# A change to a kernel

A Trainium2 kernel in raw Bass for eight cores. Each change is traced through the code before it is run; then its result is given, and at the end why.

## The inputs

From the reference program:

~~~python
kernel_name = 'mk_xattn_seq_d2_seqx_r8_12c2cf'
~~~

The reference program's inputs, by name, type and shape, before any split over the cores:

~~~text
x: float32 [8, 256, 256]
ctx_2048: float32 [8, 64, 256]
mask_BxS2_ik0: int32 [8, 64]
L0_xattn_ln1_scale: float32 [256]
L0_xattn_ln1_offset: float32 [256]
L0_xattn_wq1: float32 [256, 2048]
L0_xattn_bq1: float32 [2048]
L0_xattn_wk1: float32 [256, 2048]
L0_xattn_bk1: float32 [2048]
L0_xattn_wv1: float32 [256, 2048]
L0_xattn_bv1: float32 [2048]
L0_xattn_wo1: float32 [2048, 256]
L0_xattn_bo1: float32 [256]
L0_xattn_bias_k1: float32 [1, 1, 16, 128]
L0_xattn_bias_v1: float32 [1, 1, 16, 128]
L0_xattn_ln2_scale: float32 [256]
L0_xattn_ln2_offset: float32 [256]
L0_xattn_wq2: float32 [256, 2048]
L0_xattn_bq2: float32 [2048]
L0_xattn_wk2: float32 [256, 2048]
L0_xattn_bk2: float32 [2048]
L0_xattn_wv2: float32 [256, 2048]
L0_xattn_bv2: float32 [2048]
L0_xattn_wo2: float32 [2048, 256]
L0_xattn_bo2: float32 [256]
L0_xattn_bias_k2: float32 [1, 1, 16, 128]
L0_xattn_bias_v2: float32 [1, 1, 16, 128]
L0_xattn_ln_mlp_scale: float32 [256]
L0_xattn_ln_mlp_offset: float32 [256]
L0_xattn_w_fc1: float32 [256, 1024]
L0_xattn_b_fc1: float32 [1024]
L0_xattn_w_fc2: float32 [1024, 256]
L0_xattn_b_fc2: float32 [256]
L1_xattn_q_w: float32 [256, 256]
L1_xattn_q_b: float32 [256]
L1_xattn_kv_w: float32 [256, 512]
L1_xattn_kv_b: float32 [512]
L1_xattn_out_w: float32 [256, 256]
L1_xattn_out_b: float32 [256]
L1_xattn_postnorm_w: float32 [256]
L1_xattn_mlp_w1: float32 [256, 1024]
L1_xattn_mlp_b1: float32 [1024]
L1_xattn_mlp_w2: float32 [1024, 256]
L1_xattn_mlp_b2: float32 [256]
~~~

## The kernel

This version passes the check below. Parts that the changes do not touch are left out, as marked.

~~~python
from contextlib import ExitStack
from concourse import mybir
F32 = mybir.dt.float32
F32R = mybir.dt.float32r
BF16 = mybir.dt.bfloat16
I32 = mybir.dt.int32
ALU = mybir.AluOpType
ACT = mybir.ActivationFunctionType
AX = mybir.AxisListType
P = 128
B, Q, T, D = 8, 256, 64, 256
H, K = 16, 128
LAYERS = 2
DC = D // P
QT = Q // P
T1 = T + 1
GH = 4
NG = H // GH
G = LAYERS * NG
GW = GH * DC * P
KINDS = ("k", "v", "q", "o")
SLOTS = 4
GC = GH * T1
PAIRS = GH // 2
F = 4 * D
FC = F // P
H1, DH = 16, 16
HH = H1 // DC
PAIRS_1 = H1 // 2
PM = PAIRS_1 // DC
N1 = Q + T
LAT_1 = (0, N1 + T)
NR = Q + 2 * T
NORMS = 4
LN_EPS, RMS_EPS = 1e-5, 1e-6
MASKED = -1e30
PRODUCTS = [(0, 0), (0, 1), (1, 0)]
PAIR_ROWS = 2 * DH
ROWS = len(PRODUCTS) * PAIR_ROWS
ROW_MASK = ROWS
ROW_MAX = ROWS + 1
SINGLE = slice(ROWS, P)
KV, FOLD, LOG, VWB, TURN, AV = 0, 1, 3, 5, 6, 7
FC1, FC2 = 1, (0, 6)
CB = 5
QB, KB, VB = (7, 6), (0, 1), 4
LATB = (4, 5)
QS = (4, 6)
KS = ((2, 6), (4, 6))
MAXB, SECOND, CTXB, OUTB = 0, 4, 6, 7
TURN_MAX = (2, 3)
TURN_PV, TURN_ATTN = 2, 3
OUTB_LAST, YB, FREE = 1, (0, 7), 5
WARM_BANK = (KV, FREE)
TURNS = [("kv", 0), ("h", 0), ("kv", 1), ("kv", 2), ("p", 0), ("kv", 3), ("p", 1), ("kv", 4), ("p", 2), ("p", 3), ("kv", 5),
         ("h", 1), ("kv", 6), ("p", 4), ("p", 5), ("p", 7), ("h", 2)]
FC1_PASSES = [(0, 0), (1, 0), (0, 1)]
AHEAD, EARLY = 4, 2
LAG = 3
VALUES_BETWEEN = {5: (0, 0), 6: (0, 2), 7: (1, 0)}
VALUES_AFTER = {5: (0, 1), 7: (1, 1)}
WARM_UP = 10
WARM_NORM, WARM_TURN = (5, 8), 5
CONSTS = {}
_at = 0
for _name, _width in (("bk", LAYERS * H), ("bv", LAYERS * H), ("biask", LAYERS * H), ("biasv", LAYERS * H),
                      ("bq", LAYERS * H), ("norm", NORMS * 2 * DC), ("b1", 2 * FC), ("qb", DC), ("kb", DC), ("head", 2)):
    CONSTS[_name] = (_at, _at + _width)
    _at += _width
NCONST = _at
ROWS_BC = ("b2_0", "b2_1", "vb", "ob")
L1W = ("q", "k", "v", "o")
def build_program(nc, a, out):
    with ExitStack() as ctx:
        def sb(name, shape, dt=F32, c=ctx):
            return c.enter_context(nc.sbuf_tensor(name, shape, dt))
        sems = {}
        def sem(name):
            if name not in sems:
                sems[name] = ctx.enter_context(nc.semaphore(name))
            return sems[name]
        def wait(eng, name, value):
            if value > 0:
                eng.wait_ge(sem(name), value)
        ps = ctx.enter_context(nc.psum_tensor("ps", [P, 8, 512], F32))
        x_sb = sb("x_sb", [P, QT, D])
        ctxT = sb("ctxT", [P, DC, T])
        ident = sb("ident", [P, P])
        ones = sb("ones", [P, P])
        mhalf = sb("mhalf", [P, 1])
        consts = sb("consts", [P, NCONST])
        rows_bc = sb("rows_bc", [P, len(ROWS_BC), D])
        stats = sb("stats", [P, QT, 6])
        meanvar = sb("meanvar", [P, QT, 2])
        vareps = sb("vareps", [P, QT, 1])
        rstd = sb("rstd", [P, QT, 1])
        meansq = sb("meansq", [P, QT, 1])
        z_sb = sb("z_sb", [P, QT, D])
        hT = sb("hT", [P, DC, Q])
        hT_hi = sb("hT_hi", [P, DC, Q], F32R)
        hT_lo = sb("hT_lo", [P, DC, Q], F32R)
        ones_r = sb("ones_r", [P, P], F32R)
        warm = sb("warm", [P, 512], BF16)
        warm_act = sb("warm_act", [P, 1])
        mask_i = sb("mask_i", [P, T], I32)
        mask_f = sb("mask_f", [P, T])
        mask_g = sb("mask_g", [P, T])
        l1w = sb("l1w", [P, len(L1W), DC, D])
        mlp0 = ExitStack()
        w_hi0 = sb("w_hi0", [P, 2 * FC * D], F32R, c=mlp0)
        w_lo0 = sb("w_lo0", [P, 2 * FC * D], F32R, c=mlp0)
        mlp0.close()
        q_all = sb("q_all", [P, DC, Q])
        q_hi = sb("q_hi", [P, DC, Q], F32R)
        q_lo = sb("q_lo", [P, DC, Q], F32R)
        latT = sb("latT", [P, DC, Q])
        k_all = sb("k_all", [P, DC, Q])
        k_hi = sb("k_hi", [P, DC, NR], F32R)
        k_lo = sb("k_lo", [P, DC, NR], F32R)
        vlat = sb("vlat", [P, QT, H1, 2, DH])
        mx1 = sb("mx1", [P, QT, PAIRS_1, P - ROWS])
        attn = sb("attn", [P, DC, QT, P])
        aT = sb("aT", [P, DC, Q])
        squares = sb("squares", [P, QT, D])
        out_sb = sb("out_sb", [P, QT, D])
        ring_s = ExitStack()
        ring_0 = sb("ring_0", [P, len(KINDS), GW], c=ring_s)
        ring_s.close()
        Qst = sb("Qst", [P, PAIRS_1, Q], F32R)
        stacker = sb("stacker", [P, 4, PM, P], F32R)
        ring_1 = sb("ring_1", [P, len(KINDS), GW])
        ring_2x = ExitStack()
        ring_2 = sb("ring_2", [P, len(KINDS), GW], c=ring_2x)
        ring_3 = sb("ring_3", [P, len(KINDS), GW], c=ring_2x)
        ring_2x.close()
        w_hi1 = sb("w_hi1", [P, 2 * FC * D], F32R)
        w_lo1 = sb("w_lo1", [P, 2 * FC * D], F32R)
        ring = (ring_0, ring_1, ring_2, ring_3)
        part1 = ExitStack()
        bvd = sb("bvd", [P, LAYERS * H], c=part1)
        kT = sb("kT", [P, LAYERS * H, T1], c=part1)
        vT = sb("vT", [P, LAYERS * H, T], c=part1)
        kv_raw = sb("kv_raw", [P, 2, 2 * GH * T], c=part1)
        bqk = sb("bqk", [P, 2, GC], c=part1)
        bqk_hi = sb("bqk_hi", [P, NG, GC], F32R, c=part1)
        bqk_lo = sb("bqk_lo", [P, NG, GC], F32R, c=part1)
        WK_hi = sb("WK_hi", [P, NG, DC, GC], F32R, c=part1)
        WK_lo = sb("WK_lo", [P, NG, DC, GC], F32R, c=part1)
        VW_hi = sb("VW_hi", [P, NG, PAIRS, D], F32R, c=part1)
        VW_lo = sb("VW_lo", [P, NG, PAIRS, D], F32R, c=part1)
# ... lines 151 to 155 left out
        p_sb = sb("p_sb", [P, 2, QT, GC], c=part1)
        pn = sb("pn", [P, 2, QT, GH * T], c=part1)
        pT_hi = sb("pT_hi", [P, 2, PAIRS, Q], F32R, c=part1)
        pT_lo = sb("pT_lo", [P, 2, PAIRS, Q], F32R, c=part1)
        part1.close()
        part2 = ExitStack()
        xb = sb("xb", [P, QT, D], c=part2)
        lat = sb("lat", [P, QT, D], c=part2)
        hidden = ExitStack()
        gT = sb("gT", [P, FC, Q], c=hidden)
        gT_hi = sb("gT_hi", [P, FC, Q], F32R, c=hidden)
        gT_lo = sb("gT_lo", [P, FC, Q], F32R, c=hidden)
        hidden.close()
        plat = sb("plat", [P, 2, 2, 2 * QT + 1, Q], c=part2)
        pv_raw = sb("pv_raw", [P, NG, Q], c=part2)
        Kst = sb("Kst", [P, PAIRS_1, 2, N1], F32R, c=part2)
        single = sb("single", [P, 2, N1], c=part2)
        vctx = sb("vctx", [P, H1, 2, DH], c=part2)
        kctx = sb("kctx", [P, DC, T], c=part2)
        rsum = sb("rsum", [P, DC, QT, HH], c=part2)
        part2.close()
        block = ctx.enter_context(nc.Block())
        def out_bank(g):
            return OUTB if g < NG - 1 else OUTB_LAST
        def heads_at(e):
            return slice((1 - e) * T, (1 - e) * T + N1)
        def const(name, lo=0, hi=None):
            first, end = CONSTS[name]
            return consts[:, first + lo:(end if hi is None else first + hi)]
        def heads_of(g):
            return slice(g * GH, (g + 1) * GH)
        def wring(g, kind):
            return ring[g % SLOTS][:, KINDS.index(kind), :]
        def kv_bank(g):
            return TURN if g < G - 1 else KV
        def p_bank(g):
            return KV if g == G - 2 else TURN
        def w_of(g, kind, h, c, lo=0, hi=P):
            at = (h * DC + c) * P
            return wring(g, kind)[:, at + lo:at + hi]
        def w_in(eng, g, kind):
            eng.wait_ge(sem(f"w{kind}_in{g % SLOTS}"), 16 * (g // SLOTS + 1))
        w_full = [ring[n][:].rearrange("p k w -> p (k w)") for n in range(2)]
        w_hi = [w_hi0[:], w_hi1[:]]
        w_lo = [w_lo0[:], w_lo1[:]]
        def fc1_w(w, m, f):
            return w[:, m * F + f * P:m * F + (f + 1) * P]
        def fc2_w(w, f):
            return w[:, DC * F + f * D:DC * F + (f + 1) * D]
        W_PART = tuple(slice(i * FC * D // 2, (i + 1) * FC * D // 2) for i in range(4))
        W_HALF = (slice(0, DC * F), slice(DC * F, DC * F + FC * D))
        x_dram = a["x"].rearrange("(t p) d -> p t d", p=P)
        out_dram = out.rearrange("(t p) d -> p t d", p=P)
        def by_head(t):
            return t.rearrange("p t (h k) -> p t h k", k=T1)
        log_banks = ps[:, LOG:LOG + QT, 0:GC]
        fold_banks = ps[:, FOLD:FOLD + DC, 0:GC]
        @block.sync
        def _(sp):
            def group_loads(g, kinds):
                used = {"k": "kv_mm", "v": "kv_mm", "q": "kfold_mm", "o": "vfold_mm"}
                for kind in kinds:
                    wait(sp, used[kind], g - SLOTS + 1)
                    if kind == "o":
                        wait(sp, "bvw_done", g - SLOTS + 1)
                    sp.dma_start(wring(g, kind), a["wgroups"][g, KINDS.index(kind)]
                                 ).then_inc(sem(f"w{kind}_in{g % SLOTS}"), 16)
# ... lines 223 to 235 left out
            def mlp_loads(n):
                sp.wait_ge(sem("kfold_mm"), SLOTS + n + 1)
                sp.wait_ge(sem("bvw_done"), SLOTS + n + 1)
                sp.wait_ge(sem("vfold_mm"), SLOTS + n + 1)
                for half in range(2):
                    sp.dma_start(w_full[n][:, W_HALF[half]], a["wmlp"][n][:, W_HALF[half]]
                                 ).then_inc(sem(f"mlpw_in{n}{half}"), 16)
# ... lines 243 to 250 left out
            sp.wait_ge(sem("out_done"), 16 * QT)
        @block.gpsimd
        def _(pool):
            nc.gpsimd.memset(warm[:], 1.0).then_inc(sem("warm_done"), 1)
            nc.gpsimd.memset(ident[:], 0.0).then_inc(sem("ident_zero"), 1)
            nc.gpsimd.memset(rowc[:], 0.0).then_inc(sem("rowc_zero"), 1)
            nc.gpsimd.memset(ones_r[:].bitcast(F32), 1.0)
            nc.gpsimd.memset(mhalf[:], -0.5)
            nc.gpsimd.memset(ones[:], 1.0).then_inc(sem("pool_const"), 1)
            pool.wait_ge(sem("ident_zero"), 1)
            nc.gpsimd.affine_select(out=ident[:], in_=ident[:], compare_op=ALU.not_equal, fill=1.0, base=0,
                                    pattern=[[-1, P]], channel_multiplier=1).then_inc(sem("ident_done"), 1)
            pool.wait_ge(sem("const_in"), 16)
            nc.gpsimd.tensor_copy(kT[:, :, T], const("biask")).then_inc(sem("bias_cols"), 1)
            def root(n):
                pool.wait_ge(sem("vareps_done"), n + 1)
                nc.gpsimd.tensor_tensor(rstd[:], vareps[:], mhalf[:].unsqueeze(1).broadcast_to([P, QT, 1]), ALU.pow
                                        ).then_inc(sem("rstd_done"), 1)
            def low_weights(n, halves):
                for half in halves:
                    pool.wait_ge(sem("w_hi_done"), 4 * n + 2 * half + 2)
                    wait(pool, f"w_lo_done{n}", half)
                    nc.gpsimd.tensor_tensor(w_lo[n][:, W_HALF[half]], w_full[n][:, W_HALF[half]],
                                            w_hi[n][:, W_HALF[half]].bitcast(F32), ALU.subtract
                                            ).then_inc(sem(f"w_lo_done{n}"), 1)
            def query_bias(g):
                pool.wait_ge(sem("kT_done"), g + 1)
                pool.wait_ge(sem("bias_cols"), 1)
                wait(pool, "bqkl_done", g - 1)
                nc.gpsimd.tensor_tensor(bqk[:, g % 2].rearrange("p (h t) -> p h t", t=T1), kT[:, heads_of(g), :],
                                        const("bq", g * GH, (g + 1) * GH).unsqueeze(2).broadcast_to([P, GH, T1]), ALU.mult
                                        ).then_inc(sem("bqk_done"), 1)
                pool.wait_ge(sem("bqkh_done"), g + 1)
                nc.gpsimd.tensor_tensor(bqk_lo[:, g % NG], bqk[:, g % 2], bqk_hi[:, g % NG].bitcast(F32), ALU.subtract
                                        ).then_inc(sem("bqkl_done"), 1)
            def row_constant(g):
                w_in(pool, g, "o")
                wait(pool, "rowc_done", GH * g)
                nc.gpsimd.tensor_tensor(bvw[:], wring(g, "o").rearrange("p (h d) -> p h d", d=D),
                                        const("biasv", g * GH, (g + 1) * GH).unsqueeze(2).broadcast_to([P, GH, D]), ALU.mult
                                        ).then_inc(sem("bvw_done"), 1)
                pool.wait_ge(sem("bvw_done"), g + 1)
                for h in range(GH):
                    wait(pool, "rowc_done", GH * g + h)
                    nc.gpsimd.tensor_tensor(rowc[:, g // NG], rowc[:, g // NG], bvw[:, h], ALU.add
                                            ).then_inc(sem("rowc_done"), 1)
            pool.wait_ge(sem("pool_const"), 1)
# ... lines 298 to 308 left out
            pool.wait_ge(sem("av_mm"), G)
            pool.wait_ge(sem("rstd_done"), LAYERS + 1)
            pool.wait_ge(sem("ident_done"), 1)
            for e in range(2):
                wait(pool, "single_rows", e)
                nc.gpsimd.tensor_copy(single[SINGLE, e, :], ident[SINGLE, ROW_MAX + e:ROW_MAX + e + 1].broadcast_to([P - ROWS, N1])
                                      ).then_inc(sem("single_rows"), 1)
            pool.wait_ge(sem("mask_done"), 1)
            pool.wait_ge(sem("single_rows"), 2)
            row = slice(ROW_MASK, ROW_MASK + 1)
            nc.gpsimd.tensor_copy(single[row].rearrange("p e n -> p (e n)")[:, Q:Q + 2 * T].rearrange("p (e t) -> p e t", t=T),
                                  mask_g[row].unsqueeze(1).broadcast_to([1, 2, T])
                                  ).then_inc(sem("single_rows"), 1)
            pool.wait_ge(sem("single_rows"), 3)
            nc.gpsimd.memset(vctx[:], 0.0).then_inc(sem("vctx_ones"), 1)
            pool.wait_ge(sem("vctx_ones"), 1)
            for e in range(2):
                nc.gpsimd.memset(vctx[e * T:(e + 1) * T, e::2, 1, :], 1.0).then_inc(sem("vctx_ones"), 1)
            pool.wait_ge(sem("vctx_ones"), 3)
            pool.wait_ge(sem("w_lo_v_done"), 2)
            nc.gpsimd.memset(stacker[:].bitcast(F32), 0.0).then_inc(sem("stacker_done"), 1)
            pool.wait_ge(sem("stacker_done"), 1)
            for j, halves in enumerate(PRODUCTS):
                for side, half in enumerate(halves):
                    nc.gpsimd.tensor_copy(stacker[:, 2 * side + half, :, j * PAIR_ROWS:(j + 1) * PAIR_ROWS],
                                          ident[:].rearrange("p (i r) -> p i r", r=PAIR_ROWS)).then_inc(sem("stacker_done"), 1)
            pool.wait_ge(sem("fc2_mm"), QT)
            nc.gpsimd.memset(mx1[:], 0.0).then_inc(sem("mx_zero"), 1)
            pool.wait_ge(sem("mx_zero"), 1)
            nc.gpsimd.memset(mx1[:, :, :, 0:1], -1.0).then_inc(sem("mx_zero"), 1)
            pool.wait_ge(sem("mx_zero"), 2)
            nc.gpsimd.memset(vlat[:, :, :, 1, :], 1.0).then_inc(sem("vlat_ones"), 1)
            pool.wait_ge(sem("vlat_ones"), 1)
            for m in range(DC):
                nc.gpsimd.tensor_copy(Qst[SINGLE, m * PM:(m + 1) * PM, :].rearrange("p i q -> p (i q)"),
                                      ident[SINGLE, ROW_MASK:ROW_MASK + 1].broadcast_to([P - ROWS, PM * Q])
                                      ).then_inc(sem("q_single"), 1)
                pool.wait_ge(sem("q_single"), m + 1)
                if m == 0:
                    for full, high, low, name in ((k_all[:, 1, :], k_hi[:, 1, T:T + Q], k_lo[:, 1, T:T + Q], "k"),
                                                  (q_all[:, 1, :], q_hi[:, 1, :], q_lo[:, 1, :], "q")):
                        pool.wait_ge(sem(f"{name}_all"), DC)
                        nc.gpsimd.tensor_copy(high, full).then_inc(sem(f"{name}1_hi"), 1)
                        pool.wait_ge(sem(f"{name}1_hi"), 1)
                        nc.gpsimd.tensor_tensor(low, full, high.bitcast(F32), ALU.subtract).then_inc(sem(f"{name}1_lo"), 1)
                        pool.wait_ge(sem(f"{name}1_lo"), 1)
            low_weights(1, (0, 1))
            root(3)
        @block.tensor
        def _(pe):
            def mm(o, w, r, start=True, stop=True, **k):
                return pe.matmul(o, w, r, start=start, stop=stop, **k)
            def turn_bank_free(kind, i):
                at = TURNS.index((kind, i))
                if at:
                    before, n = TURNS[at - 1]
                    name, each = {"h": ("hT_done", DC), "kv": ("vT_done", 1), "p": ("ptl_done", 1)}[before]
                    pe.wait_ge(sem(name), each * (n + 1))
            def A(g):
                wait(pe, "kvraw_done", g)
                for n, kind in enumerate("kv"):
                    w_in(pe, g, kind)
                    w = wring(g, kind).rearrange("p (i e c k) -> p i e c k", i=PAIRS, e=2, c=DC)
                    for c in range(DC):
                        for e in range(2):
                            ins = mm(ps[T * e:T * e + T, KV, n * GH * T:(n + 1) * GH * T].rearrange("p (i k) -> p i k", k=K),
                                     ctxT[:, c, :], w[:, :, e, c, :], c == 0, c == DC - 1)
                ins.then_inc(sem("kv_mm"), 1)
            def Tkv(g):
                pe.wait_ge(sem("kvraw_done"), g + 1)
                if kv_bank(g) == TURN:
                    turn_bank_free("kv", g)
                for i in range(2 * PAIRS):
                    ins = pe.transpose(ps[:, kv_bank(g), i * P:(i + 1) * P], kv_raw[:, g % 2, i * P:(i + 1) * P], ident[:])
                ins.then_inc(sem("kvt_mm"), 1)
            def Bk(g):
                w_in(pe, g, "q")
                pe.wait_ge(sem("kT_done"), g + 1)
                wait(pe, "wkl_done", g)
                for h in range(GH):
                    for m in range(DC):
                        ins = mm(ps[:, FOLD + m, h * T1:(h + 1) * T1], w_of(g, "q", h, m), kT[:, g * GH + h, :])
                ins.then_inc(sem("kfold_mm"), 1)
            def C(g):
                w_in(pe, g, "o")
                pe.wait_ge(sem("vT_done"), g + 1)
                wait(pe, "vwl_done", g)
                for j in range(PAIRS):
                    for e in range(2):
                        h = 2 * j + e
                        ins = mm(ps[T * e:T * e + T, VWB, j * D:(j + 1) * D], vT[:, g * GH + h, :],
                                 wring(g, "o")[:, h * D:(h + 1) * D])
                ins.then_inc(sem("vfold_mm"), 1)
            def E(g):
# ... lines 403 to 406 left out
                for qt in range(QT):
                    rows = slice(qt * P, (qt + 1) * P)
                    for n, w in enumerate((WK_hi, WK_lo)):
                        for m in range(DC):
                            mm(ps[:, LOG + qt, 0:GC], hT_hi[:, m, rows], w[:, g % NG, m, :], n == 0 and m == 0, False)
                    for b in (bqk_hi, bqk_lo):
                        mm(ps[:, LOG + qt, 0:GC], ones_r[:], b[:, g % NG, :], False, False)
                    pe.wait_ge(sem("hTl_done"), DC * (g // NG + 1))
                    for m in range(DC):
                        ins = mm(ps[:, LOG + qt, 0:GC], hT_lo[:, m, rows], WK_hi[:, g % NG, m, :], False, m == DC - 1)
                ins.then_inc(sem("logit_mm"), 1)
            def Ft(g):
                pe.wait_ge(sem("pn_done"), g + 1)
                if p_bank(g) == TURN:
                    turn_bank_free("p", g)
                else:
                    pe.wait_ge(sem("vT_done"), G)
                for j in range(PAIRS):
                    for qt in range(QT):
                        ins = pe.transpose(ps[:, p_bank(g), j * Q + qt * P:j * Q + (qt + 1) * P],
                                           pn[:, g % 2, qt, j * P:(j + 1) * P], ident[:])
                ins.then_inc(sem("p_mm"), 1)
            def Gv(g):
                pe.wait_ge(sem("ptl_done"), g + 1)
                pe.wait_ge(sem("vwl_done"), g + 1)
                if g == NG:
                    pe.wait_ge(sem("z_done"), 2 * QT)
                for qt in range(QT):
                    rows = slice(qt * P, (qt + 1) * P)
                    for j in range(PAIRS):
                        for n, (p, w) in enumerate(((pT_hi, VW_hi), (pT_lo, VW_hi), (pT_hi, VW_lo))):
                            ins = mm(ps[:, AV, qt * D:(qt + 1) * D], p[:, g % 2, j, rows], w[:, g % NG, j, :],
                                     False, g % NG == NG - 1 and (j, n) == (PAIRS - 1, 2), skip_group_check=True)
                ins.then_inc(sem("av_mm"), 1)
            def X():
                pe.wait_ge(sem("x_in"), 16)
                for qt in range(QT):
                    mm(ps[:, AV, qt * D:(qt + 1) * D], ident[:], x_sb[:, qt, :], qt == 0, False, skip_group_check=True)
            def R(layer):
                pe.wait_ge(sem("rowc_done"), GH * NG * (layer + 1))
                for qt in range(QT):
                    mm(ps[:, AV, qt * D:(qt + 1) * D], ones[:], rowc[:, layer], False, False, skip_group_check=True)
            def turn_norm(n):
                if n < NORMS - 1:
                    turn_bank_free("h", n)
                else:
                    pe.wait_ge(sem("pctx_done"), PAIRS_1)
                for qt in range(QT):
                    pe.wait_ge(sem("z_done"), QT * n + qt + 1)
                    for m in range(DC):
                        ins = pe.transpose(ps[:, TURN, m * Q + qt * P:m * Q + (qt + 1) * P], z_sb[:, qt, m * P:(m + 1) * P],
                                           ident[:])
                ins.then_inc(sem("h_mm"), 1)
            def keep_warm(count, bank):
                for _ in range(count):
                    mm(ps[:, bank, :], warm[:, 0:P], warm[:])
            pe.wait_ge(sem("warm_done"), 1)
            keep_warm(WARM_UP, LOG)
# ... lines 465 to 478 left out
            def mlp(n):
# ... lines 480 to 482 left out
                def fc1(f, m, passes):
# ... lines 484 to 492 left out
                    for w, h in passes:
                        ins = mm(ps[:, FC1 + f % 4, 0:Q], fc1_w((w_hi, w_lo)[w][n], m, f), (hT_hi, hT_lo)[h][:, m, :],
                                 m == 0 and (w, h) == FC1_PASSES[0], m == DC - 1 and (w, h) == FC1_PASSES[-1])
                    if m == DC - 1 and (w, h) == FC1_PASSES[-1]:
                        ins.then_inc(sem("fc1_mm"), 1)
                def fc2(f):
# ... lines 499 to 505 left out
                    for qt in range(QT):
                        rows = slice(qt * P, (qt + 1) * P)
                        for j, (g, w) in enumerate(((gT_hi, w_hi), (gT_lo, w_hi), (gT_hi, w_lo))):
                            ins = mm(ps[:, FC2[qt], 0:D], g[:, f, rows], fc2_w(w[n], f), f == 0 and j == 0,
                                     f == FC - 1 and j == 2)
                        if f == FC - 1:
# ... lines 512 to 523 left out
            def context():
                pe.wait_ge(sem("l1w_in"), 16)
                pe.wait_ge(sem("vwl_done"), G)
                for m in range(DC):
                    for c in range(DC):
                        mm(ps[:, CB, m * T:(m + 1) * T], kw[:, c, m * P:(m + 1) * P], ctxT[:, c, :], c == 0, c == DC - 1)
                for e in range(2):
                    for c in range(DC):
                        ins = mm(ps[e * T:(e + 1) * T, CB, DC * T:DC * T + D], ctxT[:, c, :], vw[:, c, :], c == 0, c == DC - 1)
                ins.then_inc(sem("vc_mm"), 1)
            context()
# ... lines 535 to 537 left out
            for u in range(QT):
                pe.wait_ge(sem("lat_done"), u + 1)
                for m in range(DC):
                    ins = pe.transpose(ps[:, LATB[m], u * P:(u + 1) * P], lat[:, u, m * P:(m + 1) * P], ident[:])
                    if u == QT - 1:
                        ins.then_inc(sem("lat_t_mm"), 1)
            pe.wait_ge(sem("latT_done"), DC)
            for m in range(DC):
                for bank, w, made in ((KB[m], kw, "kk_mm"), (QB[m], qw, "q_mm")):
                    for c in range(DC):
                        ins = mm(ps[:, bank, 0:Q], w[:, c, m * P:(m + 1) * P], latT[:, c, :], c == 0, c == DC - 1)
                    ins.then_inc(sem(made), 1)
            def stack_q(m):
                pe.wait_ge(sem(f"q{m}_lo"), 1)
                if m:
                    pe.wait_ge(sem("kst_a_done"), 2)
                for i in range(PM):
                    for n, part in enumerate((q_hi, q_lo)):
                        ins = mm(ps[:, QS[m] + i // 2, (i % 2) * Q:(i % 2 + 1) * Q], stacker[:, n, i, :], part[:, m, :], n == 0, n == 1)
                    if i % 2:
                        ins.then_inc(sem("qs_mm"), 1)
            def stack_k(m, half):
                pe.wait_ge(sem(f"k{m}_lo"), 1)
                pe.wait_ge(sem("kc_lo"), DC)
                pe.wait_ge(sem("stacker_done"), 1 + 2 * len(PRODUCTS))
                if m == 0:
                    wait(pe, "q_all", DC * half)
                else:
                    pe.wait_ge(sem("qst_done"), 2 * (1 + half))
                    pe.wait_ge(sem("vl_done"), 1)
                for b in range(2):
                    for n, part in enumerate((k_hi, k_lo)):
                        ins = mm(ps[:, KS[m][half] + b, 0:NR], stacker[:, 2 + n, 2 * half + b, :], part[:, m, :], n == 0, n == 1)
                ins.then_inc(sem("ks_mm"), 1)
            stack_k(0, 0); stack_q(0); stack_k(0, 1)
            def latent_values(u):
                if u == 0:
                    pe.wait_ge(sem("qst_done"), 1)
                for c in range(DC):
                    ins = mm(ps[:, VB, u * D:(u + 1) * D], latT[:, c, u * P:(u + 1) * P], vw[:, c, :], c == 0, c == DC - 1)
                if u == QT - 1:
                    ins.then_inc(sem("vl_mm"), 1)
            def first(n):
                i, qt = divmod(n, QT)
                if n == 0:
                    pe.wait_ge(sem("kconst_done"), PAIRS_1)
                    pe.wait_ge(sem("q_single"), 1)
                    pe.wait_ge(sem("qst_done"), 1)
                    pe.wait_ge(sem("k_all"), DC)
                if n in (0, QT):
                    pe.wait_ge(sem("kst_d_done"), 2 * i + 2)
                if n == 2 * QT:
                    pe.wait_ge(sem("qst_done"), 2)
                    pe.wait_ge(sem("kst_a_done"), 2)
                if n == QT * PM:
                    pe.wait_ge(sem("q_single"), DC)
                    pe.wait_ge(sem("qst_done"), 2 * DC)
                    pe.wait_ge(sem("kst_a_done"), 6)
                wait(pe, "mx_done", n - 1)
                for e in range(2):
                    ins = mm(ps[:, MAXB + 2 * (n % 2) + e, 0:N1], Qst[:, i, qt * P:(qt + 1) * P], Kst[:, i, e, :])
                ins.then_inc(sem("max_mm"), 1)
            def turn_max(i):
                pe.wait_ge(sem("mx_done"), QT * (i + 1))
                for qt in range(QT):
                    ins = mm(ps[SINGLE, TURN_MAX[qt], N1:N1 + P], mx1[:, qt, i, :], ident[:])
                ins.then_inc(sem("mxt_mm"), 1)
            def second(i):
                pe.wait_ge(sem("qmax_done"), i + 1)
                if i == 0:
                    pe.wait_ge(sem("kst_a_done"), 6)
                keys = Kst[:, i].rearrange("p e n -> p (e n)")
                for e in range(2):
                    if i:
                        pe.wait_ge(sem("plat_done"), 2 * i - 1 + e)
                    for c in range(QT):
                        ins = mm(ps[:, SECOND + e, c * Q:(c + 1) * Q], keys[:, LAT_1[e] + c * P:LAT_1[e] + (c + 1) * P], Qst[:, i, :])
                    ins.then_inc(sem("lat_mm"), 1)
                wait(pe, "pctx_done", i)
                mm(ps[:, CTXB, 0:Q], keys[:, Q:Q + 2 * T], Qst[:, i, :]).then_inc(sem("ctxp_mm"), 1)
            def values(g, blocks=range(QT + 1), heads=range(GH)):
                if blocks[0] == 0:
                    pe.wait_ge(sem("plat_done"), 2 * (2 * g + heads[-1] // 2 + 1))
                    pe.wait_ge(sem("pctx_done"), 2 * g + heads[-1] // 2 + 1)
                    if out_bank(g) == OUTB:
                        wait(pe, "raw_done", g)
                    if g == 0:
                        pe.wait_ge(sem("vl_done"), 1)
                        pe.wait_ge(sem("vc_done"), 2)
                for c in blocks:
                    for i in heads:
                        s, e = divmod(i, 2)
                        v = vlat[:, c, GH * g + i] if c < QT else vctx[:, GH * g + i]
                        p = plat[:, g % 2, s, 2 * e + c if c < QT else 2 * QT, :]
                        ins = mm(ps[32 * i:32 * i + 32, out_bank(g), 0:Q], v.rearrange("p r d -> p (r d)"), p, c == 0, c == QT)
                if blocks[-1] == QT and heads[-1] == GH - 1:
                    ins.then_inc(sem("o_mm"), 1)
            def turn_values(m):
                pe.wait_ge(sem("raw_done"), 2 * m + 2)
                pe.wait_ge(sem("qmax_done"), PAIRS_1)
                wait(pe, "attn_done", m)
                for u in range(QT):
                    for g in range(2):
                        ins = pe.transpose(ps[:, TURN_PV, u * D + g * P:u * D + (g + 1) * P],
                                           pv_raw[:, 2 * m + g, u * P:(u + 1) * P], ident[:])
                ins.then_inc(sem("pv_turned"), 1)
            def turn_attn(m):
                pe.wait_ge(sem("attn_done"), m + 1)
                wait(pe, "aT_done", m)
                for u in range(QT):
                    ins = pe.transpose(ps[:, TURN_ATTN, u * P:(u + 1) * P], attn[:, m, u, :], ident[:])
                ins.then_inc(sem("attn_turned"), 1)
            first(0); latent_values(0)
            pe.wait_ge(sem("kst_d_done"), 4)
            first(1); latent_values(1)
            first(2); stack_q(1); turn_max(0); first(3)
            stack_k(1, 0); stack_k(1, 1)
            for i in range(2, PAIRS_1):
                first(2 * i)
                if i > LAG:
                    second(i - LAG)
                if i in VALUES_BETWEEN:
                    group, part = VALUES_BETWEEN[i]
                    values(group, (part,))
                turn_max(i - 1); first(2 * i + 1)
                if i == LAG:
                    second(0)
                if i in VALUES_AFTER:
                    group, part = VALUES_AFTER[i]
                    values(group, (part,))
            second(PAIRS_1 - 3)
            turn_max(PAIRS_1 - 1)
            values(1, (2,))
            second(PAIRS_1 - 2)
            values(2, (0,))
            turn_values(0)
            second(PAIRS_1 - 1)
            values(2, (1, 2))
            def residual_rows(u):
                pe.wait_ge(sem("xb_done"), 2)
                if u == 0:
                    pe.wait_ge(sem("mx_done"), QT * PAIRS_1)
                else:
                    pe.wait_ge(sem("raw_done"), NG - 1)
                mm(ps[:, YB[u], 0:D], ident[:], xb[:, u, :], True, False)
            def out_rows(c):
                pe.wait_ge(sem("aT_done"), c + 1)
                for u in range(QT):
                    ins = mm(ps[:, YB[u], 0:D], aT[:, c, u * P:(u + 1) * P], ow[:, c, :], False, c == DC - 1)
                    if c == DC - 1:
                        ins.then_inc(sem("y_mm"), 1)
            values(NG - 1, heads=(0, 1))
            turn_attn(0)
            values(NG - 1, heads=(2, 3))
            residual_rows(0)
            turn_values(1)
            residual_rows(1)
            out_rows(0)
            turn_attn(1)
            out_rows(1)
            mlp(1)
        @block.scalar
        def _(act):
            A_ = nc.scalar.activation
            def wk_hi(g):
                act.wait_ge(sem("kfold_mm"), g + 1)
                wait(act, "logit_mm", g - NG + 1)
                A_(WK_hi[:, g % NG], fold_banks, ACT.Copy).then_inc(sem("wkh_done"), 1)
            def kv_out(g):
                act.wait_ge(sem("kv_mm"), g + 1)
                wait(act, "kvt_mm", g - 1)
                A_(kv_raw[:, g % 2], ps[:, KV, :], ACT.Copy).then_inc(sem("kvraw_done"), 1)
            def bqk_high(g):
                act.wait_ge(sem("bqk_done"), g + 1)
                wait(act, "logit_mm", g - NG + 1)
                A_(bqk_hi[:, g % NG], bqk[:, g % 2], ACT.Copy).then_inc(sem("bqkh_done"), 1)
            def vw_hi(g):
                act.wait_ge(sem("vfold_mm"), g + 1)
                wait(act, "av_mm", g - NG + 1)
                A_(VW_hi[:, g % NG].rearrange("p j d -> p (j d)"), ps[:, VWB, :], ACT.Copy).then_inc(sem("vwh_done"), 1)
            def exp(g):
                act.wait_ge(sem("sub_done"), g + 1)
                A_(p_sb[:, g % 2], p_sb[:, g % 2], ACT.Exp, scale=float(K) ** -0.5).then_inc(sem("exp_done"), 1)
            def pt_hi(g):
                act.wait_ge(sem("p_mm"), g + 1)
                wait(act, "av_mm", g - 1)
                A_(pT_hi[:, g % 2].rearrange("p j q -> p (j q)"), ps[:, p_bank(g), :], ACT.Copy).then_inc(sem("pth_done"), 1)
            def turned_norm(n):
                act.wait_ge(sem("h_mm"), n + 1)
                first = CONSTS["norm"][0] + n * 2 * DC
                for m in range(DC):
                    ins = A_(hT[:, m, :], ps[:, TURN, m * Q:(m + 1) * Q], ACT.Identity,
                             scale=consts[:, first + m:first + m + 1], bias=consts[:, first + DC + m:first + DC + m + 1])
                    ins.then_inc(sem("hT_done"), 1)
            def w_high(n, part):
                act.wait_ge(sem(f"mlpw_in{n}{part // 2}"), 16)
                A_(w_hi[n][:, W_PART[part]], w_full[n][:, W_PART[part]], ACT.Copy).then_inc(sem("w_hi_done"), 1)
            act.wait_ge(sem("pool_const"), 1)
            A_(warm_act[:], ones[:, 0:1], ACT.Exp)
# ... lines 737 to 746 left out
            act.wait_ge(sem("bvw_done"), G)
            for part in range(len(W_PART)):
                w_high(1, part)
            def mlp(n, func):
                turned_norm(LAYERS + n)
# ... lines 752 to 759 left out
                for f in range(FC):
# ... lines 761 to 763 left out
                    if n == 0:
                        act.wait_ge(sem("single_rows"), 3)
                        A_(Kst[SINGLE, f], single[SINGLE], ACT.Copy).then_inc(sem("kconst_done"), 1)
            act.wait_ge(sem("av_mm"), G)
            act.wait_ge(sem("vareps_done"), LAYERS + 1)
# ... lines 769 to 776 left out
            def q_stacked(m):
                for b in range(2):
                    act.wait_ge(sem("qs_mm"), 2 * m + b + 1)
                    A_(Qst[0:ROWS, m * PM + 2 * b:m * PM + 2 * b + 2, :].rearrange("p i q -> p (i q)"), ps[0:ROWS, QS[m] + b, :], ACT.Copy
                       ).then_inc(sem("qst_done"), 1)
            def k_stacked(m, half):
                act.wait_ge(sem("ks_mm"), 2 * m + half + 1)
                for e in range(2):
                    A_(Kst[0:ROWS, m * PM + 2 * half:m * PM + 2 * half + 2, e, :], ps[0:ROWS, KS[m][half]:KS[m][half] + 2, heads_at(e)], ACT.Copy,
                       scale=const("head", e, e + 1)[0:ROWS]).then_inc(sem("kst_a_done"), 1)
            q_stacked(0); k_stacked(0, 1)
            A_(warm_act[:], ones[:, 0:1], ACT.Exp)
            q_stacked(1); k_stacked(1, 0); k_stacked(1, 1)
            def exps(i):
                g, s = divmod(i, 2)
                wait(act, "o_mm", g - 1)
                for e in range(2):
                    act.wait_ge(sem("lat_mm"), 2 * i + e + 1)
                    A_(plat[:, g % 2, s, e * QT:(e + 1) * QT, :].rearrange("p c q -> p (c q)"), ps[:, SECOND + e, :], ACT.Exp,
                       scale=1.0 / DH).then_inc(sem("plat_done"), 1)
                act.wait_ge(sem("ctxp_mm"), i + 1)
                A_(plat[:, g % 2, s, 2 * QT, :], ps[:, CTXB, 0:Q], ACT.Exp, scale=1.0 / DH).then_inc(sem("pctx_done"), 1)
            def raw(g):
                act.wait_ge(sem("o_mm"), g + 1)
                A_(pv_raw[:, g, :], ps[:, out_bank(g), 0:Q], ACT.Copy).then_inc(sem("raw_done"), 1)
            def turned_attn(m):
                act.wait_ge(sem("attn_turned"), m + 1)
                A_(aT[:, m, :], ps[:, TURN_ATTN, 0:Q], ACT.Copy).then_inc(sem("aT_done"), 1)
# ... lines 805 to 819 left out
        def _(dve):
            V = nc.vector
            def kv_turned(g):
                dve.wait_ge(sem("kvt_mm"), g + 1)
                for n, (dst, bias, made) in enumerate(((kT, const("bk"), "kT_done"), (vT, bvd[:], "vT_done"))):
                    V.tensor_tensor(dst[:, heads_of(g), 0:T],
                                    ps[:, kv_bank(g), n * GH * T:(n + 1) * GH * T].rearrange("p (h t) -> p h t", t=T),
                                    bias[:, heads_of(g)].unsqueeze(2).broadcast_to([P, GH, T]), ALU.add).then_inc(sem(made), 1)
            def wk_lo(g):
                dve.wait_ge(sem("wkh_done"), g + 1)
                V.tensor_tensor(WK_lo[:, g % NG], fold_banks, WK_hi[:, g % NG].bitcast(F32), ALU.subtract
                                ).then_inc(sem("wkl_done"), 1)
            def vw_lo(g):
                dve.wait_ge(sem("vwh_done"), g + 1)
                V.tensor_tensor(VW_lo[:, g % NG].rearrange("p j d -> p (j d)"), ps[:, VWB, :],
                                VW_hi[:, g % NG].rearrange("p j d -> p (j d)").bitcast(F32), ALU.subtract
                                ).then_inc(sem("vwl_done"), 1)
            def pt_lo(g):
                dve.wait_ge(sem("pth_done"), g + 1)
                V.tensor_tensor(pT_lo[:, g % 2].rearrange("p j q -> p (j q)"), ps[:, p_bank(g), :],
                                pT_hi[:, g % 2].rearrange("p j q -> p (j q)").bitcast(F32), ALU.subtract
                                ).then_inc(sem("ptl_done"), 1)
            def maxima(g):
                dve.wait_ge(sem("logit_mm"), g + 1)
                V.tensor_reduce(mx[:, g % 2], by_head(log_banks), AX.X, ALU.max).then_inc(sem("mxl_done"), 1)
            def less_max(g):
                dve.wait_ge(sem("mxl_done"), g + 1)
                V.tensor_tensor(by_head(p_sb[:, g % 2]), by_head(log_banks),
                                mx[:, g % 2].unsqueeze(3).broadcast_to([P, QT, GH, T1]), ALU.subtract
                                ).then_inc(sem("sub_done"), 1)
            def sums(g):
                dve.wait_ge(sem("exp_done"), g + 1)
                V.tensor_reduce(sm[:, g % 2], by_head(p_sb[:, g % 2]), AX.X, ALU.add).then_inc(sem("sum_done"), 1)
                dve.wait_ge(sem("sum_done"), g + 1)
                V.reciprocal(rs[:, g % 2], sm[:, g % 2]).then_inc(sem("rs_done"), 1)
            def weights(g):
                dve.wait_ge(sem("rs_done"), g + 1)
                wait(dve, "p_mm", g - 1)
                V.tensor_tensor(pn[:, g % 2].rearrange("p t (h k) -> p t h k", k=T), by_head(p_sb[:, g % 2])[:, :, :, 0:T],
                                rs[:, g % 2].unsqueeze(3).broadcast_to([P, QT, GH, T]), ALU.mult).then_inc(sem("pn_done"), 1)
            x_sum = ps[:, AV, :].rearrange("p (t d) -> p t d", t=QT)
            norm_source = (x_sb[:], x_sum, x_sum)
            def norm_stats(n):
                if n:
                    dve.wait_ge(sem("av_mm"), NG * n)
                for qt in range(QT):
                    V.bn_stats(stats[:, qt, :], norm_source[n][:, qt, :]).then_inc(sem("stats_done"), 1)
                for qt in range(QT):
                    dve.wait_ge(sem("stats_done"), QT * n + qt + 1)
                    V.bn_aggr(meanvar[:, qt, :], stats[:, qt, :]).then_inc(sem("var_done"), 1)
                dve.wait_ge(sem("var_done"), QT * (n + 1))
                V.tensor_scalar(vareps[:], meanvar[:, :, 1:2], LN_EPS, None, ALU.add).then_inc(sem("vareps_done"), 1)
            def norm_rows(n):
                dve.wait_ge(sem("rstd_done"), n + 1)
                wait(dve, "h_mm", n)
                for qt in range(QT):
                    if n < NORMS - 1:
                        ins = V.tensor_scalar(z_sb[:, qt, :], norm_source[n][:, qt, :], meanvar[:, qt, 0:1], rstd[:, qt, :],
                                              ALU.subtract, ALU.mult)
                    else:
                        ins = V.tensor_scalar(z_sb[:, qt, :], ps[:, YB[qt], 0:D], rstd[:, qt, :], None, ALU.mult)
                    ins.then_inc(sem("z_done"), 1)
            def norm_halves(n):
                for m in range(DC):
                    dve.wait_ge(sem("hT_done"), DC * n + m + 1)
                    V.tensor_copy(hT_hi[:, m, :], hT[:, m, :]).then_inc(sem("hTh_done"), 1)
                    dve.wait_ge(sem("hTh_done"), DC * n + m + 1)
                    V.tensor_tensor(hT_lo[:, m, :], hT[:, m, :], hT_hi[:, m, :].bitcast(F32), ALU.subtract
                                    ).then_inc(sem("hTl_done"), 1)
# ... lines 889 to 912 left out
            vb3 = vb_row.rearrange("p (h d) -> p h d", d=DH)
            def low_weights(part):
                dve.wait_ge(sem("w_hi_done"), part + 1)
                V.tensor_tensor(w_lo[0][:, W_PART[part]], w_full[0][:, W_PART[part]], w_hi[0][:, W_PART[part]].bitcast(F32),
                                ALU.subtract).then_inc(sem("w_lo_v_done"), 1)
            def mlp(n, src, dst, made):
# ... lines 919 to 947 left out
            dve.wait_ge(sem("lat_t_mm"), 2)
            V.tensor_copy(latT[:, 1, :], ps[:, LATB[1], 0:Q]).then_inc(sem("latT_done"), 1)
            def halves(full, high, low, name, count):
                V.tensor_copy(high, full).then_inc(sem(f"{name}_hi"), 1)
                dve.wait_ge(sem(f"{name}_hi"), count)
                V.tensor_tensor(low, full, high.bitcast(F32), ALU.subtract).then_inc(sem(f"{name}_lo"), 1)
            dve.wait_ge(sem("kctx_done"), 1)
            for m in range(DC):
                both = [part[:, m, :].rearrange("p (a t) -> p a t", t=T)[:, 0::NR // T - 1] for part in (k_hi, k_lo)]
                halves(kctx[:, m, :].unsqueeze(1).broadcast_to([P, 2, T]), *both, "kc", m + 1)
            dve.wait_ge(sem("k_all"), 1)
            halves(k_all[:, 0, :], k_hi[:, 0, T:T + Q], k_lo[:, 0, T:T + Q], "k0", 1)
            dve.wait_ge(sem("q_all"), 1)
            halves(q_all[:, 0, :], q_hi[:, 0, :], q_lo[:, 0, :], "q0", 1)
            dve.wait_ge(sem("ks_mm"), 1)
            for i in range(2):
                for e in range(2):
                    V.tensor_scalar(Kst[0:ROWS, i, e, :], ps[0:ROWS, KS[0][0] + i, heads_at(e)], const("head", e, e + 1)[0:ROWS], None,
                                    ALU.mult).then_inc(sem("kst_d_done"), 1)
            def latent_values():
                dve.wait_ge(sem("vl_mm"), 1)
                dve.wait_ge(sem("vlat_ones"), 1)
                for u in range(QT):
                    ins = V.tensor_tensor(vlat[:, u, :, 0, :], ps[:, VB, u * D:(u + 1) * D].rearrange("p (h d) -> p h d", d=DH),
                                          vb3, ALU.add)
                ins.then_inc(sem("vl_done"), 1)
            def maximum(n):
                i, qt = divmod(n, QT)
                dve.wait_ge(sem("max_mm"), n + 1)
                V.tensor_reduce(mx1[:, qt, i, 1:3], ps[:, MAXB + 2 * (n % 2):MAXB + 2 * (n % 2) + 2, 0:N1], AX.X, ALU.max
                                ).then_inc(sem("mx_done"), 1)
            def max_rows(i):
                dve.wait_ge(sem("mxt_mm"), i + 1)
                dve.wait_ge(sem("q_single"), i // PM + 1)
                if i < PAIRS_1 - 1:
                    dve.wait_ge(sem("max_mm"), QT * (i + 2))
                V.tensor_scalar(Qst[SINGLE, i, :].rearrange("p (t q) -> p t q", t=QT), ps[SINGLE, TURN_MAX[0]:TURN_MAX[1] + 1, N1:N1 + P],
                                -1.0, None, ALU.mult).then_inc(sem("qmax_done"), 1)
            dve.wait_ge(sem("mx_zero"), 2)
            maximum(0); maximum(1); latent_values()
            for i in range(1, PAIRS_1):
                maximum(2 * i); max_rows(i - 1); maximum(2 * i + 1)
            max_rows(PAIRS_1 - 1)
            dve.wait_ge(sem("lat_done"), QT)
            V.tensor_tensor(xb[:], lat[:], ob_row.unsqueeze(1).broadcast_to([P, QT, D]), ALU.add).then_inc(sem("xb_done"), 1)
            for m in range(DC):
                dve.wait_ge(sem("pv_turned"), m + 1)
                heads = ps[:, TURN_PV, :].rearrange("p (u h r) -> p u h r", u=QT, r=2 * DH)
                V.reciprocal(rsum[:, m], heads[:, :, :, DH]).then_inc(sem("rsum_done"), 1)
                dve.wait_ge(sem("rsum_done"), m + 1)
                V.tensor_tensor(attn[:, m].rearrange("p u (h d) -> p u h d", d=DH), heads[:, :, :, 0:DH],
                                rsum[:, m].unsqueeze(3).broadcast_to([P, QT, HH, DH]), ALU.mult).then_inc(sem("attn_done"), 1)
            dve.wait_ge(sem("square_done"), QT)
            V.tensor_scalar(vareps[:], meansq[:], RMS_EPS, None, ALU.add).then_inc(sem("vareps_done"), 1)
            mlp(1, lat[:], out_sb, "out_made")
def kernel(**inputs):
    import numpy as np
    import concourse.bacc as bacc
    from concourse.bass_utils import run_bass_kernel_spmd
    v = {k: np.asarray(x) for k, x in inputs.items()}
    l0, l1 = "L0_xattn_", "L1_xattn_"
    def cols(w):
        return w.reshape(-1, P).T
    groups = []
    for n in range(LAYERS):
        wq, wk, wv, wo = (v[f"{l0}w{c}{n + 1}"] for c in "qkvo")
# ... lines 1014 to 1043 left out
    aps = {k: nc.dram_tensor(f"in_{k}", x.shape, mybir.dt.from_np(x.dtype), kind="ExternalInput").ap()
           for k, x in in_maps[0].items()}
    out = nc.dram_tensor("out_0", (Q, D), F32, kind="ExternalOutput").ap()
    build_program(nc, aps, out)
    r = run_bass_kernel_spmd(nc, [{f"in_{k}": x for k, x in m.items()} for m in in_maps], core_ids=list(range(B)))
    return np.stack([r.results[b]["out_0"] for b in range(B)])
~~~

## The check

Each version is built for the chip and then run in the instruction-level simulator with its race detector on. The run must end, and the outputs must be finite and agree with the reference within bounds. A version can fail by a data race, a semaphore race, a deadlock, NaN or inf, wrong values, a read of memory that it has not written, or a refusal by the build. The simulator fills memory that was never written with NaN and refuses most reads of bytes that still belong to an earlier tile. The race detector takes semaphore waits and drains, with what follows from them, as order. Queue order serves between TensorE's matmuls and transposes, except in the row-tile case below; on another engine it does not order a compute instruction's write after an earlier compute instruction's read, whatever the distance. It also counts as data races, when nothing orders them, two engines on one PSUM bank and 32-partition quadrant, reads included; two matmuls from different row tiles of one tiling mode into one bank and quadrant; and two Pool instructions in which different Q7 cores both read or both write the same 16 partitions, the cores being counted from each operand's start partition. A wait on an engine's compute instruction covers its earlier compute instructions. Most reads of SBUF or PSUM bytes last written under another tensor's name are refused, padding included.

## Change 1, to the kernel above

~~~diff
--- before.py
+++ after.py
@@ -56,9 +56,9 @@
          ("h", 1), ("kv", 6), ("p", 4), ("p", 5), ("p", 7), ("h", 2)]
 FC1_PASSES = [(0, 0), (1, 0), (0, 1)]
 AHEAD, EARLY = 4, 2
-LAG = 3
-VALUES_BETWEEN = {5: (0, 0), 6: (0, 2), 7: (1, 0)}
-VALUES_AFTER = {5: (0, 1), 7: (1, 1)}
+SECOND_BEFORE = {3: 1, 4: 2, 5: 3}
+SECOND_AFTER = {2: 0, 5: 4, 6: 5, 7: 6}
+VALUES = {4: (0, (0,)), 5: (0, (1, 2)), 6: (1, (0, 1)), 7: (1, (2,))}
 WARM_UP = 10
 WARM_NORM, WARM_TURN = (5, 8), 5
 CONSTS = {}
@@ -118,7 +118,7 @@
         k_hi = sb("k_hi", [P, DC, NR], F32R)
         k_lo = sb("k_lo", [P, DC, NR], F32R)
         vlat = sb("vlat", [P, QT, H1, 2, DH])
-        mx1 = sb("mx1", [P, QT, PAIRS_1, P - ROWS])
+        mx1 = sb("mx1", [P, ROWS + QT * PAIRS_1 * (P - ROWS)])
         attn = sb("attn", [P, DC, QT, P])
         aT = sb("aT", [P, DC, Q])
         squares = sb("squares", [P, QT, D])
@@ -182,6 +182,7 @@
         def const(name, lo=0, hi=None):
             first, end = CONSTS[name]
             return consts[:, first + lo:(end if hi is None else first + hi)]
+        max_slots = mx1[:, ROWS:].rearrange("p (n r) -> p n r", r=P - ROWS)
         def heads_of(g):
             return slice(g * GH, (g + 1) * GH)
         def wring(g, kind):
@@ -335,7 +336,7 @@
             pool.wait_ge(sem("fc2_mm"), QT)
             nc.gpsimd.memset(mx1[:], 0.0).then_inc(sem("mx_zero"), 1)
             pool.wait_ge(sem("mx_zero"), 1)
-            nc.gpsimd.memset(mx1[:, :, :, 0:1], -1.0).then_inc(sem("mx_zero"), 1)
+            nc.gpsimd.memset(max_slots[:, :, 0:1], -1.0).then_inc(sem("mx_zero"), 1)
             pool.wait_ge(sem("mx_zero"), 2)
             nc.gpsimd.memset(vlat[:, :, :, 1, :], 1.0).then_inc(sem("vlat_ones"), 1)
             pool.wait_ge(sem("vlat_ones"), 1)
@@ -600,7 +601,8 @@
             def turn_max(i):
                 pe.wait_ge(sem("mx_done"), QT * (i + 1))
                 for qt in range(QT):
-                    ins = mm(ps[SINGLE, TURN_MAX[qt], N1:N1 + P], mx1[:, qt, i, :], ident[:])
+                    n = QT * i + qt
+                    ins = pe.transpose(ps[:, TURN_MAX[qt], N1:N1 + P], mx1[:, n * (P - ROWS):n * (P - ROWS) + P], ident[:])
                 ins.then_inc(sem("mxt_mm"), 1)
             def second(i):
                 pe.wait_ge(sem("qmax_done"), i + 1)
@@ -652,27 +654,22 @@
             first(1); latent_values(1)
             first(2); stack_q(1); turn_max(0); first(3)
             stack_k(1, 0); stack_k(1, 1)
+            first(4)
             for i in range(2, PAIRS_1):
-                first(2 * i)
-                if i > LAG:
-                    second(i - LAG)
-                if i in VALUES_BETWEEN:
-                    group, part = VALUES_BETWEEN[i]
-                    values(group, (part,))
                 turn_max(i - 1); first(2 * i + 1)
-                if i == LAG:
-                    second(0)
-                if i in VALUES_AFTER:
-                    group, part = VALUES_AFTER[i]
-                    values(group, (part,))
-            second(PAIRS_1 - 3)
+                if i in SECOND_BEFORE:
+                    second(SECOND_BEFORE[i])
+                if i in VALUES:
+                    values(*VALUES[i])
+                if i < PAIRS_1 - 1:
+                    first(2 * i + 2)
+                if i in SECOND_AFTER:
+                    second(SECOND_AFTER[i])
             turn_max(PAIRS_1 - 1)
-            values(1, (2,))
-            second(PAIRS_1 - 2)
             values(2, (0,))
-            turn_values(0)
             second(PAIRS_1 - 1)
             values(2, (1, 2))
+            turn_values(0)
             def residual_rows(u):
                 pe.wait_ge(sem("xb_done"), 2)
                 if u == 0:
@@ -974,7 +971,7 @@
             def maximum(n):
                 i, qt = divmod(n, QT)
                 dve.wait_ge(sem("max_mm"), n + 1)
-                V.tensor_reduce(mx1[:, qt, i, 1:3], ps[:, MAXB + 2 * (n % 2):MAXB + 2 * (n % 2) + 2, 0:N1], AX.X, ALU.max
+                V.tensor_reduce(max_slots[:, n, 1:3], ps[:, MAXB + 2 * (n % 2):MAXB + 2 * (n % 2) + 2, 0:N1], AX.X, ALU.max
                                 ).then_inc(sem("mx_done"), 1)
             def max_rows(i):
                 dve.wait_ge(sem("mxt_mm"), i + 1)
~~~

### Trace

**1. Hunks in order.**
- Constants: `LAG`, `VALUES_BETWEEN` and `VALUES_AFTER` go; `SECOND_BEFORE`, `SECOND_AFTER` and `VALUES` come.
- `mx1`: from [P,2,8,32] (2048 B) to [P, 96+512] = 608 columns (2432 B). This moves every later SBUF tensor by 384 B.
- `max_slots`: columns 96.. seen as 16 slots of 32.
- Pool: the -1.0 memset goes through `max_slots`.
- `turn_max`: a 32-row matmul into `SINGLE` becomes a 128-row transpose into banks 2/3, columns 320:448.
- PE schedule: `first(4)` is hoisted, `second`/`values` are replaced, `turn_values(0)` moves after `values(2,(1,2))`.
- `maximum(n)`: writes `max_slots[:, n, 1:3]`.

**2. Slot arithmetic.** Slot n occupies columns 96+32n to 96+32n+31. The window is `mx1[:, n*32:n*32+128]`, whose last 32 columns are 32n+96 onward, which is slot n. For n=0 the window is 0..127 (slot at 96..127). For n=7 it is 224..351 (slot at 320..351). For n=15 it is 480..607, ending exactly at 608. After the transpose, slot n lies on output partitions 96..127, which is `SINGLE`. Row 96 holds -1, rows 97 and 98 the two maxima, the rest 0. `max_rows` multiplies by -1.0, giving 1, -max0, -max1 as before. `n = QT*i + qt` matches `divmod(n, QT)` in `maximum`. The values are unchanged.

**3. Is anything in the window unwritten or being written?** Partitions 0..95 of the output come from the pad or slots n-3..n-1. `memset(mx1[:], 0.0)` covers all 608 columns. DVE waits `mx_zero` 2 before `maximum(0)`, and `turn_max(i)` waits `mx_done` 2i+2, so both memsets precede the read. While PE reads windows up to slot 2i+1, DVE may write slot 2i+2, which begins one column past window 2i+1. The bytes are disjoint.

**4. Wider PSUM write: do quadrants 0..2 of banks 2/3 race?** The transpose is fp32 in and out, 128 by 128, columns 320..447 within 512, so it is legal. Other users of banks 2/3 at this stage:
- `maximum` for odd n, reading all quadrants. `turn_max(i)` waits `mx_done` 2i+2, which covers `maximum(2i+1)`.
- DVE `kst_d` reads of `KS[0][0]`, banks 2 and 3. PE waits `kst_d_done` 4 before `first(1)`.
- `max_rows(i-1)`, reading `SINGLE`. It waits `max_mm` 2i+2, so `first(2i+1)` has finished. The next PE write there is `turn_max(i)`, gated by `maximum(2i+1)`, which DVE issues after `max_rows(i-1)`; that wait covers it.
- After the last trip, `turn_values(0)` writes bank 2 and waits `qmax_done` 8.

Starting flags clear bits, not data, by the Trainium skill's PSUM page, so `first(2i+1)` writing columns 0:320 with start leaves 320:448 readable. No group stays open in banks 2/3.

**5. Even banks with the early `first(2i+2)`.** `first(2i+2)` writes banks 0/1 and waits `mx_done` 2i+1, that is `maximum(2i)`, their last reader. For i=2: `first(6)` waits 5. For i=6: `first(14)` waits 13. At i=7 it is skipped. `first(4)` follows `stack_k(1, 1)`, waits `mx_done` 3 and keeps its n==4 waits. `first(8)` keeps the `QT * PM` waits. Every n from 0 to 15 is issued once.

**6. Can `second` deadlock?** `second(i)` needs `qmax_done` i+1; `max_rows(i)` needs `turn_max(i)` and, below 7, `first(2i+3)`.
- Trip i=2: `turn_max(1)`, `first(5)`, `first(6)`, `second(0)`. It needs `first(3)`: issued.
- Trip 3: `second(1)` needs `first(5)`. Trip 4: `second(2)` needs `first(7)`.
- Trip 5: `second(3)` needs `first(9)`; later `second(4)` needs `turn_max(4)` and `first(11)`, both in this trip before it.
- Trip 6: `second(5)` needs `first(13)`. Trip 7: `second(6)` needs `first(15)`.
- Tail: `second(7)` follows `turn_max(7)`, whose `max_rows` has no `max_mm` wait.

Seconds run 0..7 in order, so the `plat_done` 2i-1+e and `pctx_done` i counts stay valid. Banks 4, 5 and 6 are free at `second(0)` through `kst_a_done` 6.

**7. Values against ACT.** `values(0,(0,))` on trip 4 needs `plat_done` 4: seconds 0 and 1 are issued. `values(0,(1,2))` finishes `o_mm` 1 before `second(4)`, and `exps(4)` waits for 1. `values(1,(0,1))` on trip 6 needs `plat_done` 8 (`second(3)` issued) and `raw_done` 1. `values(1,(2,))` gives `o_mm` 2 before `second(6)`; `exps(6)` waits for 2. `values(2,(0,))` needs `plat_done` 12 and `raw_done` 2. Bank 7 carries each of groups 0 to 2 in block order 0, 1, 2, with start only at c==0.

The ACT order of `raw` lies in left-out lines. Does some placement that used to work now hang? Before, `values(0,2)` followed `second(3)`, `values(1,0)` followed `second(4)`, `values(1,2)` followed `second(5)`, and `values(2,0)` followed `second(6)`. Each of those pairs still holds, with no later `exps` demanded before the same `o_mm`. So a `raw(0)` anywhere from after `exps(2)` to after `exps(4)` is served, and `raw(1)` likewise from after `exps(4)` to after `exps(6)`.

**8. `turn_values(0)` moved later.** It needs `raw_done` 2 and `qmax_done` 8. Its consumer is DVE after `max_rows(7)`. `turn_attn(0)` still follows it on PE, after `values(NG - 1, heads=(0, 1))`. Nothing in `second(7)` or `values(2,(1,2))` waits on attention. No cycle closes.

**9. SBUF shift under `mlp0`.** `w_hi0`/`w_lo0` cover 0..32768 of the shared region, and `mx1` starts at 20480. The later starts become attn 22912, aT 24960, squares 27008, out_sb 29056, ring_0 31104. The overlap of `w_lo0`'s tail with ring_0's head shrinks from 2048 to 1664 B: ring columns 0..415 instead of 0..511, still only part 0 against part 3 of `w_lo0`. The larger `mx1` lies in `w_lo0`, and its memset waits `fc2_mm` QT, after all those weight reads. attn is written after `pv_turned`, aT after `attn_turned`. Qst, stacker and ring_0 keep their mutual offsets; part1 and part2 move together.

**10. Space in bytes.** Before `mlp0`: 27256. Shared region through `w_lo1`: 31104+16384+16384+32768 = 96640. Printed part1: 80608. Together 204504. The left-out part1 declarations appear to hold `rowc` 2048, `bvw` 4096 and three statistics of 64 each, about 6336, giving 210840 against about 212,800. part2 is much smaller. It fits if those shapes are as their uses show.

**11. Removed names.** No printed line still uses `LAG` or the two value tables. The left-out ACT tail cannot be checked for them.

**12. Weighing.** No fault was found. The riskiest new access is the full-height transpose into banks 2/3 while DVE reads them. It is closed by `pe.wait_ge(sem("mx_done"), QT * (i + 1))`, together with `max_rows` being issued before the next odd maximum. The remaining doubt is the unseen ACT order. The forecast is a pass.

Verdict before the run: it passes the check (chance of passing: 88 in 100).

### Result

The version passed the check. It also gave the right result on a Trainium2 chip.

## Why change 1 passed

A near version failed with a data race:

~~~text
PsumBankConflict: PSUM bank conflict (core 0): Activation READ(ps) and the earlier PE WRITE(ps) both use PSUM bank 6, partitions 0-31, and nothing orders them: the earlier instruction is PE instruction #663 and engine Activation is only synchronized with PE instructions through #661.
Prior Instruction I-1286 :  PE Matmult out=[dt.float32@ps_set+3456:[[4096, 128], [1, 128]]] in=[dt.float32@ident_set:[[128, 128], [1, 128]], dt.float32@mx1_set+160:[[608, 128], [1, 128]]] start_tensor_calc=True stop_tensor_calc=True is_transpose=True tile_size=(128, 128) tile_position=(0, 0)  update:S[mxt_mm]++1
[cut]
~~~

From that version to this one:

~~~diff
--- before.py
+++ after.py
@@ -57,5 +57,4 @@
 FC1_PASSES = [(0, 0), (1, 0), (0, 1)]
 AHEAD, EARLY = 4, 2
-EARLY_TURNS = 2
 SECOND_BEFORE = {3: 1, 4: 2, 5: 3}
 SECOND_AFTER = {2: 0, 5: 4, 6: 5, 7: 6}
@@ -184,8 +183,4 @@
             first, end = CONSTS[name]
             return consts[:, first + lo:(end if hi is None else first + hi)]
-        def max_turned(i):
-            if i < EARLY_TURNS:
-                return ps[:, TURN_MAX[0]:TURN_MAX[1] + 1, N1:N1 + P]
-            return ps[:, CTXB, Q:2 * Q].rearrange("p (t q) -> p t q", t=QT)
         max_slots = mx1[:, ROWS:].rearrange("p (n r) -> p n r", r=P - ROWS)
         def heads_of(g):
@@ -606,10 +601,7 @@
             def turn_max(i):
                 pe.wait_ge(sem("mx_done"), QT * (i + 1))
-                if i >= EARLY_TURNS:
-                    pe.wait_ge(sem("qmax_done"), i)
-                    pe.wait_ge(sem("kst_a_done"), 6)
                 for qt in range(QT):
                     n = QT * i + qt
-                    ins = pe.transpose(max_turned(i)[:, qt, :], mx1[:, n * (P - ROWS):n * (P - ROWS) + P], ident[:])
+                    ins = pe.transpose(ps[:, TURN_MAX[qt], N1:N1 + P], mx1[:, n * (P - ROWS):n * (P - ROWS) + P], ident[:])
                 ins.then_inc(sem("mxt_mm"), 1)
             def second(i):
@@ -985,7 +977,7 @@
                 dve.wait_ge(sem("mxt_mm"), i + 1)
                 dve.wait_ge(sem("q_single"), i // PM + 1)
-                if i < EARLY_TURNS:
+                if i < PAIRS_1 - 1:
                     dve.wait_ge(sem("max_mm"), QT * (i + 2))
-                V.tensor_scalar(Qst[SINGLE, i, :].rearrange("p (t q) -> p t q", t=QT), max_turned(i)[SINGLE],
+                V.tensor_scalar(Qst[SINGLE, i, :].rearrange("p (t q) -> p t q", t=QT), ps[SINGLE, TURN_MAX[0]:TURN_MAX[1] + 1, N1:N1 + P],
                                 -1.0, None, ALU.mult).then_inc(sem("qmax_done"), 1)
             dve.wait_ge(sem("mx_zero"), 2)
~~~

The easiest place to break is the new 128-partition transpose in `turn_max`. It now writes all four quadrants of its PSUM banks, so every other engine's access to those banks must be ordered against it.

In this version the banks are `TURN_MAX`, 2 and 3, and in this phase only DVE reads them. `pe.wait_ge(sem("mx_done"), QT * (i + 1))` covers `maximum(2i+1)`, and with it the earlier `max_rows(i-1)`. In the other direction, `if i < PAIRS_1 - 1:` makes `max_rows(i)` wait for `first(2i+3)`, which writes the same banks.

The near version sent turns with i >= 2 to bank 6, `ps[:, CTXB, Q:2 * Q]`. Its message names `ps_set+3456`, which is 6*512 + 384, and `mx1_set+160`, which is n = 5. That is the second transpose of `turn_max(2)`, issued after `second(0)`. The Activation read is likely that of `exps(0)`, `ps[:, CTXB, 0:Q]`, whose `ctxp_mm` wait reaches only #661. The near version waited for `qmax_done` and `kst_a_done`, but not for `pctx_done`.

Disjoint columns do not help. The rule, from the Trainium skill's PSUM page and from the check, is that two engines on one bank and quadrant need an order, reads included. Returning to banks 2 and 3 removes the ACT reader.

The trace in hindsight. The forecast was right. Step 4 decided it: the listed readers of banks 2 and 3 are all DVE, and the `mx_done` wait covers each that comes before a transpose. The byte totals recount: 27256, 96640, 80608 and 204504, and the slot windows end at column 607. Step 7 rested on the left-out ACT order of `raw`, step 10 on inferred shapes for `rowc`, `bvw` and the statistics, and step 11 on an unseen tail. The simulator pass settles those three doubts, and the right result on the chip agrees.

To carry over. When a small PSUM write grows to all 128 partitions or moves to another bank, list every engine that reads or writes that bank in the same phase, whatever the columns, and find the semaphore wait that orders each one in both directions.
